# A change to a kernel

A Trainium2 kernel in raw Bass. Each change is traced through the code before it is run; then its result is given, and at the end why.

## The inputs

From the reference program:

~~~python
kernel_name = 'mk_dlrm_tower_d1_rec_r8_8a80e6'
~~~

The reference program's inputs, by name, type and shape:

~~~text
r_bottom_output: float32 [2048, 128]
ids: int32 [2048, 26]
tbl_0: float32 [12500, 128]
tbl_1: float32 [125000, 128]
tbl_2: float32 [1250, 128]
tbl_3: float32 [12500, 128]
tbl_4: float32 [1250, 128]
tbl_5: float32 [12500, 128]
tbl_6: float32 [12500, 128]
tbl_7: float32 [1250, 128]
tbl_8: float32 [1250, 128]
tbl_9: float32 [1000, 128]
tbl_10: float32 [12500, 128]
tbl_11: float32 [12500, 128]
tbl_12: float32 [1250, 128]
tbl_13: float32 [1250, 128]
tbl_14: float32 [12500, 128]
tbl_15: float32 [1250, 128]
tbl_16: float32 [12500, 128]
tbl_17: float32 [1250, 128]
tbl_18: float32 [1250, 128]
tbl_19: float32 [1250, 128]
tbl_20: float32 [1250, 128]
tbl_21: float32 [1000, 128]
tbl_22: float32 [1000, 128]
tbl_23: float32 [1250, 128]
tbl_24: float32 [1000, 128]
tbl_25: float32 [1250, 128]
W_top1: float32 [479, 512]
b_top1: float32 [512]
W_top2: float32 [512, 256]
b_top2: float32 [256]
W_top3: float32 [256, 1]
~~~

## The kernel

This version passes the check below.

~~~python
import concourse.bass as bass
from concourse import mybir
from contextlib import ExitStack
import numpy as np
P = 128
BATCH = 2048
TABLES = 26
NF = TABLES + 1
TABLE_ROWS = [12500, 125000, 1250, 12500, 1250, 12500, 12500, 1250, 1250, 1000, 12500, 12500, 1250, 1250,
              12500, 1250, 12500, 1250, 1250, 1250, 1250, 1000, 1000, 1250, 1000, 1250]
HOT = [4, 9, 21, 22, 24, 2]
GATHERED_TOO = [1, 0]
COLD = [t for t in range(TABLES) if t not in HOT]
HP = 125
CUT = [TABLE_ROWS[t] // HP for t in HOT]
PARTS = 2
NHOT, NCOLD = len(HOT), len(COLD)
GATHERED = [COLD + HOT[:k] for k in GATHERED_TOO]
PICKED = [list(range(k, NHOT)) for k in GATHERED_TOO]
LOADED = PICKED[0] + [n for n in range(NHOT) if n not in PICKED[0]]
NPICKED = sum(len(p) for p in PICKED)
ORDER = [0] + [t + 1 for t in COLD] + [t + 1 for t in HOT]
ROWS = 4
SBLK = ROWS * P
HALF = SBLK // 2
NSB = BATCH // SBLK
Q = 4
GPR = P // Q
GU = 4
UNITS = GPR // GU
NJ = NF - 1
H1, H2 = 512, 256
SLOTS = [(m, i) for m in range(NJ // 2) for i in range(2 * m + 2)]
NSLOT = len(SLOTS)
REST = NSLOT - P
REST_AT = 64
MGROUPS = [list(range(m, min(m + 4, NJ // 2))) for m in range(0, NJ // 2, 4)]
W1_PARTS = 4
FGROUPS = [[list(range(f, min(f + 4, 1 + len(g)))) for f in range(0, 1 + len(g), 4)] for g in GATHERED]
MAX_ROWS = 1 + max(len(g) for g in GATHERED)
def w1_rows():
    row = {}
    for i in range(NF):
        for j in range(i + 1, NF):
            row[(i, j)] = len(row)
    of = [[row.get(tuple(sorted((ORDER[i], ORDER[2 * m + 1 + k]))), -1) for m, i in SLOTS] for k in range(2)]
    gap = [-1] * (REST_AT - REST)
    rest = of[0][P:] + gap + of[1][P:] + gap
    return [of[0][:P], of[1][:P], rest, [len(row) + d for d in range(P)]]
def dlrm_tower(nc, bottom, ids, hot_ids, tables, w1, b1, w2, b2, w3, out):
    F32 = mybir.dt.float32
    F32R = mybir.dt.float32r
    I32 = mybir.dt.int32
    U32 = mybir.dt.uint32
    ALU = mybir.AluOpType
    ACT = mybir.ActivationFunctionType
    with ExitStack() as ctx:
        def sb(name, shape, dt=F32):
            return ctx.enter_context(nc.sbuf_tensor(name, shape, dt))
        def psum(name, shape):
            return ctx.enter_context(nc.psum_tensor(name, shape, F32))
        def sem(name):
            return ctx.enter_context(nc.semaphore(name))
        idx_all = sb("idx_all", [P, NSB, ROWS, MAX_ROWS - 1], U32)
        idx_cur = sb("idx_cur", [P, ROWS, MAX_ROWS - 1], U32)
        rows = sb("rows", [P, ROWS, MAX_ROWS, P])
        hot_hi = [sb(f"hot_hi_{n}", [HP, CUT[n], P], F32R) for n in range(NHOT)]
        hot_lo = [sb(f"hot_lo_{n}", [HP, CUT[n], P], F32R) for n in range(NHOT)]
        hot_idf = sb("hot_idf", [P, NSB, HALF], F32R)
        onehot = sb("onehot", [HP, 2, PARTS, max(CUT) // PARTS, HALF], F32R)
        rowid = {c: sb(f"rowid_{c}", [HP, c]) for c in sorted(set(CUT))}
        embT = sb("embT", [P, 2, P, 32])
        botT = sb("botT", [P, 2, HALF])
        gram = sb("gram", [P, NJ, 2 * GPR])
        zrow = sb("zrow", [P, 2 * P, Q])
        zT = sb("zT", [P, 3, HALF])
        h1T = sb("h1T", [P, H1 // P, HALF])
        h2T = sb("h2T", [P, H2 // P, HALF])
        yrow = sb("yrow", [1, HALF])
        w1_sb = sb("w1_sb", [P, W1_PARTS, H1])
        w2_sb = sb("w2_sb", [P, H1 // P, H2])
        w3_sb = sb("w3_sb", [P, H2 // P])
        b1_sb = sb("b1_sb", [P, H1 // P])
        b2_sb = sb("b2_sb", [P, H2 // P])
        ident = sb("ident", [P, P])
        identR = sb("identR", [P, P], F32R)
        perm = sb("perm", [P, 32, Q])
        def beside(tile, k):
            flat = rows[0:HP, tile, 1:, :].rearrange("p f d -> p (f d)")
            before = CUT[LOADED[k - 1]] * P if k % 2 else 0
            return flat[:, before:before + CUT[LOADED[k]] * P]
        places = [gram[:].rearrange("p j g -> p (j g)")[0:HP, 0:CUT[LOADED[0]] * P],
                  h1T[:].rearrange("p o b -> p (o b)")[0:HP, 0:CUT[LOADED[1]] * P],
                  *(beside(3 - (k - 2) // 2, k) for k in range(2, NHOT))]
        staging = {n: places[k] for k, n in enumerate(LOADED)}
        hot_int = w1_sb[0:2 * NHOT, 0:NSB * HALF // H1, :].rearrange("p c n -> p (c n)").bitcast(I32)
        featP = psum("featP", [P, 2, 4, P])
        gramP = psum("gramP", [P, 2, 512])
        idsP = psum("idsP", [P, 2, 2, HALF])
        postP = psum("postP", [P, 2, 512])
        ids_in = sem("ids_in")
        hot_ids_in = sem("hot_ids_in")
        table_in = [sem(f"table_in_{n}") for n in range(NHOT)]
        weights_in = sem("weights_in")
        hi_ready = sem("hi_ready")
        lo_ready = sem("lo_ready")
        ident_zero = sem("ident_zero")
        ident_ready = sem("ident_ready")
        rowid_ready = sem("rowid_ready")
        idf_zero = sem("idf_zero")
        consts_ready = sem("consts_ready")
        idx_ready = sem("idx_ready")
        gathers_begun = sem("gathers_begun")
        rows_in = [[sem(f"rows_in_{r}_{g}") for g in range(len(FGROUPS[r // 2]))] for r in range(ROWS)]
        bottom_in = [sem(f"bottom_in_{r}") for r in range(ROWS)]
        rows_used = [sem(f"rows_used_{r}") for r in range(ROWS)]
        onehot_ready = sem("onehot_ready")
        onehot_used = sem("onehot_used")
        ids_full = [sem(f"ids_full_{b}") for b in range(2)]
        feat_full = [sem(f"feat_full_{b}") for b in range(2)]
        feat_free = [sem(f"feat_free_{b}") for b in range(2)]
        gram_full = [sem(f"gram_full_{b}") for b in range(2)]
        gram_free = [sem(f"gram_free_{b}") for b in range(2)]
        post_full = [sem(f"post_full_{b}") for b in range(2)]
        post_free = [sem(f"post_free_{b}") for b in range(2)]
        y_stored = sem("y_stored")
        y_free = sem("y_free")
        bottom_t = bottom.rearrange("(t p) d -> t p d", p=P)
        NWEIGHTS = 5
        def start(h):
            hots = [("hot", h, n) for n in PICKED[h]]
            groups = [("rows", 2 * h, g) for g in range(len(FGROUPS[h]))]
            steps = hots[:3] + groups[:2]
            for k in range(max(len(hots) - 3, len(groups) - 2)):
                steps += hots[3 + k:4 + k] + groups[2 + k:3 + k]
            return steps
        def matrices(h):
            groups = [("rows", 2 * h + 1, g) for g in range(len(FGROUPS[h]))]
            steps = []
            for u in range(UNITS):
                steps += [("gram", 2 * h, u)] + groups[u - 1:u] * (u > 0)
            steps += groups[UNITS - 1:]
            return steps + [("gram", 2 * h + 1, u) for u in range(UNITS)]
        def tower(h):
            return ([("pairs", h, c) for c in range(len(MGROUPS))] + [("pairsT", h, 0), ("pairsT", h, 1)]
                    + [("hidden1", h, 0), ("hidden1", h, 1), ("hidden2", h, 0), ("y", h, 0)])
        BEFORE = [1, 0, 1, 0, 1, 0, 2, 0, 2, 2]
        def half(s, h, more):
            fill = start(1 - h) if h == 0 or more else []
            steps = [(s, step) for step in matrices(h)]
            for before, step in zip(BEFORE, tower(h)):
                steps += [(s + h, f) for f in fill[:before]] + [(s, step)]
                fill = fill[before:]
            return steps + [(s + h, f) for f in fill]
        FEAT = [x for h in range(2) for x in start(h) + matrices(h) if x[0] != "gram"]
        HOT_OF = [[("hot", h, n) for n in PICKED[h]] for h in range(2)]
        GRAM = [("gram", r, u) for r in range(ROWS) for u in range(UNITS)]
        IDS = [(h, v) for h in range(2) for v in range((len(PICKED[h]) + 1) // 2)]
        POST = tower(0) + tower(1)
        VECTOR_STEPS = [(kind, h, c) for h in range(2) for kind, c in
                        (("pairs", 1), ("hidden1", 0), ("hidden2", 0))]
        def used(ring, s, item):
            u = ring.index(item)
            return u % 2, s * len(ring[u % 2::2]) + u // 2
        def hot_at(h, n):
            return h * len(PICKED[0]) + PICKED[h].index(n)
        block = ctx.enter_context(nc.Block())
        @block.sync
        def _(sp):
            sp.dma_start(idx_all[:], ids.rearrange("(s r p) f -> p s r f", p=P, r=ROWS)).then_inc(ids_in, 16)
            sp.dma_start(hot_int, hot_ids).then_inc(hot_ids_in, 16)
            for r in range(ROWS):
                sp.dma_start(rows[:, r, 0, :], bottom_t[r]).then_inc(bottom_in[r], 16)
            for n in LOADED:
                sp.dma_start(staging[n], tables[HOT[n]].rearrange("(p c) d -> p (c d)", p=HP)).then_inc(table_in[n], 16)
            sp.wait_ge(lo_ready, NHOT)
            sp.dma_start(w1_sb[:], w1.rearrange("(c p) n -> p c n", p=P)).then_inc(weights_in, 16)
            sp.dma_start(w2_sb[:], w2.rearrange("(c p) n -> p c n", p=P)).then_inc(weights_in, 16)
            for dst, src in ((w3_sb, w3), (b1_sb, b1), (b2_sb, b2)):
                sp.dma_start(dst[:], src).then_inc(weights_in, 16)
            def store(s, h):
                b, n = used(POST, s, ("y", h, 0))
                sp.wait_ge(post_free[b], n + 2)
                sp.dma_start(out[:, bass.ds(s * SBLK + h * HALF, HALF)], yrow[0:1, :]).then_inc(y_stored, 16)
                sp.wait_ge(y_stored, s * 32 + (16 * h + 16))
                sp.sem_inc(y_free, 1)
            sp.sem_inc(y_free, 1)
            with sp.Fori(0, NSB - 1) as s:
                for h in range(2):
                    for r in (2 * h, 2 * h + 1):
                        sp.wait_ge(rows_used[r], s + 2)
                        sp.dma_start(rows[:, r, 0, :],
                                     bottom_t[bass.ds((s + 1) * ROWS + r, 1), :, :].rearrange("t p d -> (t p) d")
                                     ).then_inc(bottom_in[r], 16)
                    store(s, h)
            for h in range(2):
                store(NSB - 1, h)
            sp.wait_ge(y_stored, 2 * 16 * NSB)
        @block.gpsimd
        def _(pool):
            nc.gpsimd.memset(ident[:], 0.0).then_inc(ident_zero, 1)
            pool.wait_ge(ident_zero, 1)
            nc.gpsimd.affine_select(out=ident[:], in_=ident[:], compare_op=ALU.not_equal, fill=1.0, base=0,
                                    pattern=[[-1, P]], channel_multiplier=1).then_inc(ident_ready, 1)
            for c in rowid:
                nc.gpsimd.iota(rowid[c][:], [[1, c]], base=0, channel_multiplier=c,
                               allow_small_or_imprecise_dtypes=True).then_inc(rowid_ready, 1)
            pool.wait_ge(ids_in, 16)
            with pool.Fori(0, NSB) as s:
                for r in range(ROWS):
                    if r == 2:
                        pool.wait_ge(lo_ready, NHOT)
                    pool.wait_ge(rows_used[r], s + 1)
                    nc.gpsimd.tensor_copy(idx_cur[:, r, :],
                                          idx_all[:, bass.ds(s, 1), r, :].rearrange("p s f -> p (s f)")
                                          ).then_inc(idx_ready, 1)
                    pool.wait_ge(idx_ready, s * ROWS + (r + 1))
                    pool.sem_inc(gathers_begun, 1)
                    for k, t in enumerate(GATHERED[r // 2]):
                        nc.gpsimd.indirect_dma_start(
                            rows[:, r, k + 1, :], None, tables[t],
                            bass.IndirectOffsetOnAxis(ap=idx_cur[:, r, k:k + 1], axis=0),
                        ).then_inc(rows_in[r][(k + 1) // 4], 16)
        def copy(eng, dst, src):
            return nc.vector.tensor_copy(dst, src) if eng is nc.vector else nc.scalar.copy(dst, src)
        def copy_gram(eng, b, r, u):
            lo = r % 2 * GPR + GU * u
            for q in range(Q):
                last = copy(eng, gram[32 * q:32 * q + 32, :, lo:lo + GU],
                            gramP[32 * q:32 * q + 32, b, 0:GU * Q * NJ].rearrange(
                                "p (g c) -> p c g", g=GU)[:, q * NJ:(q + 1) * NJ, :])
            return last
        def copy_post(eng, b, kind, h, c):
            if kind == "pairs":
                for x, m in enumerate(MGROUPS[c]):
                    at, n = SLOTS.index((m, 0)), 2 * m + 2
                    op = copy(eng, zrow[:, at:at + n, :].rearrange("p n q -> p (n q)"),
                              postP[:, b, x * P:x * P + Q * n])
            elif kind == "pairsT":
                src = postP[:, b, :].rearrange("p (q k g) -> p k g q", q=Q, k=2)
                if c == 0:
                    op = copy(eng, zT[:, 0:2, :].rearrange("p k (g q) -> p k g q", q=Q), src)
                else:
                    dst = zT[:, 2, :].rearrange("p (g q) -> p g q", q=Q)
                    for k in range(2):
                        op = copy(eng, dst[REST_AT * k:REST_AT * (k + 1), :, :], src[0:REST_AT, k, :, :])
            elif kind == "y":
                op = copy(eng, yrow[0:1, :], postP[0:1, b, 0:HALF])
            else:
                for k in range(2):
                    o = 2 * c + k
                    dst = (h1T if kind == "hidden1" else h2T)[:, o, :]
                    bias = (b1_sb if kind == "hidden1" else b2_sb)[:, o:o + 1]
                    src = postP[:, b, k * HALF:(k + 1) * HALF]
                    if eng is nc.vector:
                        op = nc.vector.tensor_scalar(dst, src, bias, 0.0, ALU.add, ALU.max)
                    else:
                        op = nc.scalar.activation(dst, src, ACT.Relu, bias=bias)
            return op
        def on_vector(step):
            kind, x, y = step
            if kind == "gram":
                return y == UNITS - 2 if x % 2 == 0 else y % 4 == 2
            return step in VECTOR_STEPS
        @block.vector
        def _(dve):
            nc.vector.memset(embT[:, :, :, NF:32], 0.0).then_inc(consts_ready, 1)
            nc.vector.memset(zrow[:, NSLOT:, :], 0.0).then_inc(consts_ready, 1)
            nc.vector.memset(hot_idf[:].bitcast(F32), 0.0).then_inc(idf_zero, 1)
            dve.wait_ge(ident_ready, 1)
            nc.vector.tensor_copy(perm[:], ident[:].rearrange("p (q i) -> p i q", q=Q)).then_inc(consts_ready, 1)
            nc.vector.tensor_copy(identR[:], ident[:]).then_inc(consts_ready, 1)
            dve.wait_ge(hot_ids_in, 16)
            dve.wait_ge(idf_zero, 1)
            nc.vector.tensor_copy(hot_idf[0:2 * NHOT, :, :].rearrange("p s b -> p (s b)"),
                                  hot_int).then_inc(consts_ready, 1)
            dve.wait_ge(rowid_ready, len(rowid))
            def split(k, n):
                dve.wait_ge(hi_ready, k + 1)
                nc.vector.tensor_tensor(hot_lo[n][:].rearrange("p c d -> p (c d)"), staging[n],
                                        hot_hi[n][:].bitcast(F32).rearrange("p c d -> p (c d)"),
                                        ALU.subtract).then_inc(lo_ready, 1)
            def make_onehot(s, h, n, first=False):
                at = PICKED[h].index(n)
                b, k = used(IDS, s, (h, at // 2))
                if at % 2 == 0:
                    dve.wait_ge(ids_full[b], k + 1)
                if at == 0 and not first:
                    fb, fk = used(FEAT, s, ("hot", 1 - h, NHOT - 1))
                    dve.wait_ge(feat_full[fb], fk + (1 if h == 1 else 1 - len(FEAT[fb::2])))
                m = CUT[n] // PARTS
                for k in range(PARTS):
                    if at >= 2:
                        if k < PARTS - 1:
                            dve.wait_ge(onehot_used, s * NPICKED + (hot_at(h, n - 2) + 1))
                        else:
                            fb, fk = used(FEAT, s, ("hot", h, n - 2))
                            dve.wait_ge(feat_full[fb], fk + 1)
                    nc.vector.tensor_tensor(
                        onehot[:, at % 2, k, 0:m, :],
                        idsP[0:HP, b, at % 2, :].unsqueeze(1).to_broadcast([HP, m, HALF]),
                        rowid[CUT[n]][:, k * m:(k + 1) * m].unsqueeze(2).to_broadcast([HP, m, HALF]),
                        ALU.is_equal).then_inc(onehot_ready, 1)
            def run(steps):
                for s, step in steps:
                    kind, h, n = step
                    if kind == "hot" and n + 2 in PICKED[h]:
                        make_onehot(s, h, n + 2)
                    elif kind == "gram" and on_vector(step):
                        b, k = used(GRAM, s, step)
                        dve.wait_ge(gram_full[b], k + 1)
                        copy_gram(nc.vector, b, h, n).then_inc(gram_free[b], 1)
                    elif kind in ("pairs", "pairsT", "hidden1", "hidden2") and on_vector(step):
                        b, k = used(POST, s, step)
                        dve.wait_ge(post_full[b], k + 1)
                        if kind == "hidden1" or kind == "hidden2":
                            dve.wait_ge(weights_in, 16 * NWEIGHTS)
                        copy_post(nc.vector, b, *step).then_inc(post_free[b], 1)
            def superblock(s, more):
                for h in range(2):
                    if h == 0 or more:
                        for n in PICKED[1 - h][:2]:
                            make_onehot(s + h, 1 - h, n)
                    run(half(s, h, more))
            for free in (feat_free, gram_free, post_free):
                for b in range(2):
                    dve.sem_inc(free[b], 1)
            for k, n in enumerate(LOADED):
                split(k, n)
                if k < 2:
                    make_onehot(0, 0, n, first=True)
            run([(0, step) for step in start(0)])
            with dve.Fori(0, NSB - 1) as s:
                superblock(s, True)
            superblock(NSB - 1, False)
        @block.scalar
        def _(act):
            for n in LOADED:
                act.wait_ge(table_in[n], 16)
                nc.scalar.copy(hot_hi[n][:].rearrange("p c d -> p (c d)"), staging[n]).then_inc(hi_ready, 1)
            def copy_hot(s, h, n):
                b, k = used(FEAT, s, ("hot", h, n))
                act.wait_ge(feat_full[b], k + 1)
                for tile in range(2):
                    last = nc.scalar.copy(embT[:, tile, :, 1 + NCOLD + n], featP[:, b, tile, :])
                last.then_inc(feat_free[b], 1)
            def copy_rows(s, r, g):
                b, k = used(FEAT, s, ("rows", r, g))
                act.wait_ge(feat_full[b], k + 1)
                feats = FGROUPS[r // 2][g]
                if g == 0:
                    nc.scalar.copy(botT[:, r // 2, r % 2 * P:(r % 2 + 1) * P], featP[:, b, 0, :])
                nc.scalar.copy(embT[:, r % 2, :, feats[0]:feats[-1] + 1],
                     featP[:, b, 0:len(feats), :].rearrange("p f b -> p b f")).then_inc(feat_free[b], 1)
            def run(steps):
                for s, step in steps:
                    kind, x, y = step
                    if kind == "hot":
                        copy_hot(s, x, y)
                    elif kind == "rows":
                        copy_rows(s, x, y)
                    elif kind == "gram" and not on_vector(step):
                        b, k = used(GRAM, s, step)
                        act.wait_ge(gram_full[b], k + 1)
                        copy_gram(nc.scalar, b, x, y).then_inc(gram_free[b], 1)
                    elif kind != "gram" and not on_vector(step):
                        b, k = used(POST, s, step)
                        act.wait_ge(post_full[b], k + 1)
                        if kind == "y":
                            act.wait_ge(y_free, s * 2 + (x + 1))
                        elif kind in ("hidden1", "hidden2"):
                            act.wait_ge(weights_in, 16 * NWEIGHTS)
                        copy_post(nc.scalar, b, *step).then_inc(post_free[b], 1)
            def superblock(s, more):
                for h in range(2):
                    run(half(s, h, more))
            run([(0, step) for step in start(0)])
            with act.Fori(0, NSB - 1) as s:
                superblock(s, True)
            superblock(NSB - 1, False)
        @block.tensor
        def _(pe):
            for r in range(ROWS):
                pe.sem_inc(rows_used[r], 1)
            pe.wait_ge(ident_ready, 1)
            pe.wait_ge(consts_ready, 5)
            def spread_ids(s, h, v):
                b, k = used(IDS, s, (h, v))
                for at, n in enumerate(PICKED[h][2 * v:2 * v + 2]):
                    row = 2 * n + h
                    last = nc.tensor.matmul(idsP[:, b, at, :], identR[:, row:row + 1].to_broadcast([P, P]),
                                            hot_idf[:, bass.ds(s, 1), :].rearrange("p s b -> p (s b)"),
                                            start=True, stop=True)
                last.then_inc(ids_full[b], 1)
            def pick_hot(s, h, n, first=False):
                b, k = used(FEAT, s, ("hot", h, n))
                pe.wait_ge(feat_free[b], k + 1)
                if first or n not in PICKED[0]:
                    pe.wait_ge(lo_ready, LOADED.index(n) + 1)
                acc = featP[:, b, 0:2, :].rearrange("p t b -> p (t b)")
                m = CUT[n] // PARTS
                for k in range(PARTS):
                    pe.wait_ge(onehot_ready, s * (NPICKED * PARTS) + (hot_at(h, n) * PARTS + k + 1))
                    for c in range(m):
                        columns = onehot[:, PICKED[h].index(n) % 2, k, c, :]
                        first, end = k == c == 0, k == PARTS - 1 and c == m - 1
                        nc.tensor.matmul(acc, hot_hi[n][:, k * m + c, :], columns, start=first, stop=False)
                        lo = nc.tensor.matmul(acc, hot_lo[n][:, k * m + c, :], columns, start=False, stop=end)
                    if k < PARTS - 1:
                        lo.then_inc(onehot_used, 1)
                lo.then_inc(feat_full[b], 1)
            def transpose_rows(s, r, g):
                b, k = used(FEAT, s, ("rows", r, g))
                feats = FGROUPS[r // 2][g]
                if g == 0:
                    pe.wait_ge(bottom_in[r], (s + 1) * 16)
                pe.wait_ge(rows_in[r][g], (s + 1) * (16 * sum(1 for f in feats if f > 0)))
                pe.wait_ge(feat_free[b], k + 1)
                for m, f in enumerate(feats):
                    last = nc.tensor.transpose(featP[:, b, m, :], rows[:, r, f, :], ident[:])
                last.then_inc(feat_full[b], 1)
            def gram_unit(s, r, u):
                b, k = used(GRAM, s, ("gram", r, u))
                if u == 0:
                    for side in range(2):
                        its = [x for x in FEAT[side::2] if x in HOT_OF[r // 2] or x[:2] == ("rows", r)]
                        fb, fk = used(FEAT, s, its[-1])
                        pe.wait_ge(feat_free[fb], fk + 2)
                pe.wait_ge(gram_free[b], k + 1)
                for m in range(GU):
                    at = (GU * u + m) * Q
                    last = nc.tensor.matmul(gramP[:, b, m * Q * NJ:(m + 1) * Q * NJ],
                                            embT[:, r % 2, at:at + Q, :].rearrange("p b f -> p (b f)"),
                                            embT[:, r % 2, at:at + Q, 1:NF], start=True, stop=True)
                    if u == m == 0:
                        last.then_inc(rows_used[r], 1)
                last.then_inc(gram_full[b], 1)
            def tower_step(s, kind, h, c):
                b, k = used(POST, s, (kind, h, c))
                def copied(*item):
                    b, k = used(POST, s, item)
                    pe.wait_ge(post_free[b], k + 2)
                if kind == "pairs" and c == 0:
                    for u in (UNITS - 2, UNITS - 1):
                        gb, gk = used(GRAM, s, ("gram", 2 * h + 1, u))
                        pe.wait_ge(gram_free[gb], gk + 2)
                pe.wait_ge(post_free[b], k + 1)
                if kind == "pairs":
                    for x, m in enumerate(MGROUPS[c]):
                        last = nc.tensor.transpose(postP[:, b, x * P:(x + 1) * P],
                                                   gram[:, 2 * m:2 * m + 2, :].rearrange("p j g -> p (j g)"),
                                                   perm[:].rearrange("p i q -> p (i q)"))
                elif kind == "pairsT":
                    if c == 0:
                        for x in (len(MGROUPS) - 2, len(MGROUPS) - 1):
                            copied("pairs", h, x)
                    for q in range(Q):
                        last = nc.tensor.transpose(postP[:, b, q * P:(q + 1) * P], zrow[:, c * P:(c + 1) * P, q],
                                                   ident[:])
                elif kind == "hidden1":
                    for k in range(2):
                        o = 2 * c + k
                        bank = postP[:, b, k * HALF:(k + 1) * HALF]
                        col = slice(o * P, (o + 1) * P)
                        if o == 0:
                            pe.wait_ge(weights_in, 16 * NWEIGHTS)
                        nc.tensor.matmul(bank, w1_sb[:, 3, col], botT[:, h, :], start=True, stop=False)
                        for part in range(3):
                            if o == 0 and part != 1:
                                copied("pairsT", h, part // 2)
                            last = nc.tensor.matmul(bank, w1_sb[:, part, col], zT[:, part, :],
                                                    start=False, stop=part == 2)
                elif kind == "hidden2":
                    for o in range(H2 // P):
                        for k in range(H1 // P):
                            if o == 0 and k % 2 == 0:
                                copied("hidden1", h, k // 2)
                            last = nc.tensor.matmul(postP[:, b, o * HALF:(o + 1) * HALF],
                                                    w2_sb[:, k, o * P:(o + 1) * P],
                                                    h1T[:, k, :], start=k == 0, stop=k == H1 // P - 1)
                else:
                    copied("hidden2", h, 0)
                    for k in range(H2 // P):
                        last = nc.tensor.matmul(postP[0:1, b, 0:HALF], w3_sb[:, k:k + 1], h2T[:, k, :],
                                                start=k == 0, stop=k == H2 // P - 1)
                last.then_inc(post_full[b], 1)
            def run(steps, first=False):
                for s, step in steps:
                    kind, x, y = step
                    if kind == "rows":
                        transpose_rows(s, x, y)
                    elif kind == "gram":
                        gram_unit(s, x, y)
                    elif kind == "hot":
                        pick_hot(s, x, y, first)
                        picked = PICKED[x].index(y)
                        if (x, picked // 2 + 2) in IDS and picked % 2 == 1:
                            spread_ids(s, x, picked // 2 + 2)
                    else:
                        tower_step(s, *step)
            def superblock(s, more):
                for h in range(2):
                    if h == 0 or more:
                        for v in range(2):
                            spread_ids(s + h, 1 - h, v)
                    run(half(s, h, more))
            for v in range(2):
                spread_ids(0, 0, v)
            run([(0, step) for step in start(0)], first=True)
            with pe.Fori(0, NSB - 1) as s:
                superblock(s, True)
            superblock(NSB - 1, False)
def kernel(**inputs):
    import concourse.bacc as _bacc
    from concourse import mybir as _mybir
    from concourse.bass_utils import run_bass_kernel_spmd as _run
    nc = _bacc.Bacc("TRN2", target_bir_lowering=False, num_devices=1)
    arrays = {}
    def dram(name, a):
        a = np.ascontiguousarray(a)
        arrays[name] = a
        return nc.dram_tensor(name, a.shape, _mybir.dt.from_np(a.dtype), kind="ExternalInput").ap()
    def columns(name):
        return np.asarray(inputs[name]).reshape(-1, P).T
    w1 = np.asarray(inputs["W_top1"])
    zero = np.zeros((1, H1), w1.dtype)
    w1 = np.concatenate([w1[r:r + 1] if r >= 0 else zero for part in w1_rows() for r in part])
    all_ids = np.asarray(inputs["ids"])
    hot_ids = all_ids[:, HOT].reshape(NSB, 2, HALF, NHOT).transpose(3, 1, 0, 2).reshape(2 * NHOT, NSB * HALF)
    bottom = dram("bottom", inputs["r_bottom_output"])
    ids = dram("ids", np.ascontiguousarray(all_ids[:, max(GATHERED, key=len)]).view(np.uint32))
    hot = dram("hot_ids", hot_ids)
    tables = [dram(f"table_{t}", inputs[f"tbl_{t}"]) for t in range(TABLES)]
    w = [dram("w1", w1), dram("b1", columns("b_top1")), dram("w2", inputs["W_top2"]),
         dram("b2", columns("b_top2")), dram("w3", columns("W_top3"))]
    out = nc.dram_tensor("y", (1, BATCH), _mybir.dt.float32, kind="ExternalOutput").ap()
    dlrm_tower(nc, bottom, ids, hot, tables, *w, out)
    r = _run(nc, [arrays], core_ids=[0])
    return r.results[0]["y"].reshape(BATCH, 1)
~~~

## The check

Each version is built for the chip and then run in the instruction-level simulator with its race detector on. The run must end, and the outputs must be finite and agree with the reference within bounds. A version can fail by a data race, a semaphore race, a deadlock, NaN or inf, wrong values, a read of memory that it has not written, or a refusal by the build. The simulator fills memory that was never written with NaN and refuses most reads of bytes that still belong to an earlier tile.

## Change 1, to the kernel above

~~~diff
--- before.py
+++ after.py
@@ -35,6 +35,7 @@
 REST = NSLOT - P
 REST_AT = 64
 MGROUPS = [list(range(m, min(m + 4, NJ // 2))) for m in range(0, NJ // 2, 4)]
+GRAM_ROWS = (Q - 1) * 32 + NJ
 W1_PARTS = 4
 FGROUPS = [[list(range(f, min(f + 4, 1 + len(g)))) for f in range(0, 1 + len(g), 4)] for g in GATHERED]
 MAX_ROWS = 1 + max(len(g) for g in GATHERED)
@@ -144,7 +145,7 @@
         def tower(h):
             return ([("pairs", h, c) for c in range(len(MGROUPS))] + [("pairsT", h, 0), ("pairsT", h, 1)]
                     + [("hidden1", h, 0), ("hidden1", h, 1), ("hidden2", h, 0), ("y", h, 0)])
-        BEFORE = [1, 0, 1, 0, 1, 0, 2, 0, 2, 2]
+        BEFORE = [1, 0, 1, 0, 1, 0, 2, 0, 2, len(start(1))]
         def half(s, h, more):
             fill = start(1 - h) if h == 0 or more else []
             steps = [(s, step) for step in matrices(h)]
@@ -223,11 +224,12 @@
                         ).then_inc(rows_in[r][(k + 1) // 4], 16)
         def copy(eng, dst, src):
             return nc.vector.tensor_copy(dst, src) if eng is nc.vector else nc.scalar.copy(dst, src)
-        def copy_gram(eng, b, r, u):
+        def copy_gram(eng, b, r, u, part):
             lo = r % 2 * GPR + GU * u
-            for q in range(Q):
-                last = copy(eng, gram[32 * q:32 * q + 32, :, lo:lo + GU],
-                            gramP[32 * q:32 * q + 32, b, 0:GU * Q * NJ].rearrange(
+            for q in (2 * part, 2 * part + 1):
+                end = min(32 * q + 32, GRAM_ROWS)
+                last = copy(eng, gram[32 * q:end, :, lo:lo + GU],
+                            gramP[32 * q:end, b, 0:GU * Q * NJ].rearrange(
                                 "p (g c) -> p c g", g=GU)[:, q * NJ:(q + 1) * NJ, :])
             return last
         def copy_post(eng, b, kind, h, c):
@@ -258,10 +260,9 @@
                         op = nc.scalar.activation(dst, src, ACT.Relu, bias=bias)
             return op
         def on_vector(step):
-            kind, x, y = step
-            if kind == "gram":
-                return y == UNITS - 2 if x % 2 == 0 else y % 4 == 2
             return step in VECTOR_STEPS
+        def shared(r, u):
+            return r % 2 == 1 or u >= UNITS // 2
         @block.vector
         def _(dve):
             nc.vector.memset(embT[:, :, :, NF:32], 0.0).then_inc(consts_ready, 1)
@@ -280,6 +281,9 @@
                 nc.vector.tensor_tensor(hot_lo[n][:].rearrange("p c d -> p (c d)"), staging[n],
                                         hot_hi[n][:].bitcast(F32).rearrange("p c d -> p (c d)"),
                                         ALU.subtract).then_inc(lo_ready, 1)
+                if k == 0:
+                    dve.wait_ge(lo_ready, 1)
+                    nc.vector.memset(gram[(Q - 1) * 32:P, :, :], 0.0)
             def make_onehot(s, h, n, first=False):
                 at = PICKED[h].index(n)
                 b, k = used(IDS, s, (h, at // 2))
@@ -306,10 +310,10 @@
                     kind, h, n = step
                     if kind == "hot" and n + 2 in PICKED[h]:
                         make_onehot(s, h, n + 2)
-                    elif kind == "gram" and on_vector(step):
+                    elif kind == "gram" and shared(h, n):
                         b, k = used(GRAM, s, step)
                         dve.wait_ge(gram_full[b], k + 1)
-                        copy_gram(nc.vector, b, h, n).then_inc(gram_free[b], 1)
+                        copy_gram(nc.vector, b, h, n, 1).then_inc(gram_free[b], 1)
                     elif kind in ("pairs", "pairsT", "hidden1", "hidden2") and on_vector(step):
                         b, k = used(POST, s, step)
                         dve.wait_ge(post_full[b], k + 1)
@@ -322,14 +326,14 @@
                         for n in PICKED[1 - h][:2]:
                             make_onehot(s + h, 1 - h, n)
                     run(half(s, h, more))
-            for free in (feat_free, gram_free, post_free):
-                for b in range(2):
-                    dve.sem_inc(free[b], 1)
+            for b in range(2):
+                dve.sem_inc(feat_free[b], 1)
+                dve.sem_inc(gram_free[b], 2)
+                dve.sem_inc(post_free[b], 1)
             for k, n in enumerate(LOADED):
+                if n in PICKED[0]:
+                    make_onehot(0, 0, n, first=True)
                 split(k, n)
-                if k < 2:
-                    make_onehot(0, 0, n, first=True)
-            run([(0, step) for step in start(0)])
             with dve.Fori(0, NSB - 1) as s:
                 superblock(s, True)
             superblock(NSB - 1, False)
@@ -359,11 +363,13 @@
                         copy_hot(s, x, y)
                     elif kind == "rows":
                         copy_rows(s, x, y)
-                    elif kind == "gram" and not on_vector(step):
+                    elif kind == "gram":
                         b, k = used(GRAM, s, step)
                         act.wait_ge(gram_full[b], k + 1)
-                        copy_gram(nc.scalar, b, x, y).then_inc(gram_free[b], 1)
-                    elif kind != "gram" and not on_vector(step):
+                        copy_gram(nc.scalar, b, x, y, 0).then_inc(gram_free[b], 1)
+                        if not shared(x, y):
+                            copy_gram(nc.scalar, b, x, y, 1).then_inc(gram_free[b], 1)
+                    elif not on_vector(step):
                         b, k = used(POST, s, step)
                         act.wait_ge(post_full[b], k + 1)
                         if kind == "y":
@@ -426,11 +432,11 @@
                         its = [x for x in FEAT[side::2] if x in HOT_OF[r // 2] or x[:2] == ("rows", r)]
                         fb, fk = used(FEAT, s, its[-1])
                         pe.wait_ge(feat_free[fb], fk + 2)
-                pe.wait_ge(gram_free[b], k + 1)
+                pe.wait_ge(gram_free[b], 2 * k + 2)
                 for m in range(GU):
                     at = (GU * u + m) * Q
-                    last = nc.tensor.matmul(gramP[:, b, m * Q * NJ:(m + 1) * Q * NJ],
-                                            embT[:, r % 2, at:at + Q, :].rearrange("p b f -> p (b f)"),
+                    last = nc.tensor.matmul(gramP[0:GRAM_ROWS, b, m * Q * NJ:(m + 1) * Q * NJ],
+                                            embT[:, r % 2, at:at + Q, :].rearrange("p b f -> p (b f)")[:, 0:GRAM_ROWS],
                                             embT[:, r % 2, at:at + Q, 1:NF], start=True, stop=True)
                     if u == m == 0:
                         last.then_inc(rows_used[r], 1)
@@ -443,7 +449,7 @@
                 if kind == "pairs" and c == 0:
                     for u in (UNITS - 2, UNITS - 1):
                         gb, gk = used(GRAM, s, ("gram", 2 * h + 1, u))
-                        pe.wait_ge(gram_free[gb], gk + 2)
+                        pe.wait_ge(gram_free[gb], 2 * gk + 4)
                 pe.wait_ge(post_free[b], k + 1)
                 if kind == "pairs":
                     for x, m in enumerate(MGROUPS[c]):
~~~

### Trace

**Step 1. The hunks in order.**
- `GRAM_ROWS = (Q - 1) * 32 + NJ` = 96 + 26 = 122.
- `BEFORE[9]` becomes `len(start(1))`, so all remaining fill precedes `y`. This moves steps on PE and ACT.
- `copy_gram` takes `part`: quadrants 0,1 or 2,3, with the last one cut to partitions 96..121. It touches `gram` and `gramP`.
- `on_vector` loses its gram case; `shared(r, u)` is new.
- A memset of `gram[96:128]` follows the first split.
- DVE `run` copies part 1 of shared units and increments `gram_free`.
- `gram_free` starts at 2; start-up interleaves one-hots with splits, and DVE's `run(start(0))` goes.
- ACT copies part 0, and part 1 where the unit is not shared.
- PE waits `2 * k + 2`, writes `gramP[0:122]` and takes 122 stationary columns. The pairs wait becomes `2 * gk + 4`.

**Step 2. Constants.** GPR = 32, UNITS = 8 and NJ = 26. PICKED = [[1..5], [0..5]] and LOADED = [1,2,3,4,5,0]. FGROUPS has 6 groups for each half. `start(0)` has 11 steps and `start(1)` has 12. The tower has 4+2+2+1+1 = 10 steps, matching BEFORE's ten entries. The slice `fill[:12]` takes everything left, so nothing is lost or repeated.

**Step 3. Does `y` after the fill deadlock SP?** In trip s, SP waits `rows_used[0]` and `[1]` ≥ s+2, issues bottoms for s+1, then `store(s, 0)`. `start(1)` of s, now before `y(0, s)`, needs bottom r=2 of s. For s=0 that is loaded at the beginning. For s=1 it is issued in trip 0 after `store(0, 0)`, which needs only `y(0, 0)`. `start(0)` of s+1, before `y(1, s)`, needs bottom r=0 of s+1, issued in trip s before `store(s, 0)` on `rows_used[0]`, which gram (0,0) of s raised. Pool's gathers wait on the same grams. ACT's `y` waits `y_free` ≥ 2s+x+1, given by the preceding store, which waits on nothing later. In the last superblock h=1 has an empty fill. There is no cycle.

**Step 4. Does the later `y` expose a buffer?** `h2T` is rewritten by the next half's hidden2 copy, after a `post_full` that PE raises beyond `y`. The fill writes `botT[:, 1-h]`, while hidden1 reads `botT[:, h]`. `embT` writes in the fill follow feat matmuls issued after this half's grams. PE matmuls complete in program order (the Trainium skill, TensorE page), so those `feat_full` increments cover the gram reads. The order inside POST and FEAT is unchanged, so ring indices still match.

**Step 5. Start-up on DVE.** Could a one-hot wait on a split that comes after it?
- k=0: one-hot n=1 needs `ids_full` from PE's first `spread_ids`, which needs only `consts_ready` and the identity. Then split, `lo_ready` = 1, memset.
- k=1: one-hot n=2, then split, `lo_ready` = 2.
- k=2: one-hot n=3 waits `onehot_used` ≥ 1 and hot 1's `feat_full`. PE's pick of 1 asks `lo_ready` ≥ 1, which holds.
- k=3: n=4 waits on hot 2, which asks `lo_ready` ≥ 2.
- k=4: n=5 waits on hot 3 (`lo_ready` ≥ 3, `feat_free[0]` ≥ 2 from ACT's copy of hot 1). It also needs ids v=2, spread by PE after hot 2.
- k=5: n=0 is not in PICKED[0]; split only, `lo_ready` = 6.

ACT's hi copies come before its `run` and wait only on tables. PE takes hots 1, 2, 3 before any row group, so gathers do not enter. All five one-hots of half 0 are made in PE's order, so the removed `run(start(0))` drops nothing: its hot steps made only n=3,4,5. The chain advances.

**Step 6. The memset against the staging.** `staging[1]` lies in `gram[0:125]`. Its readers are ACT's hi copy, covered by `hi_ready` ≥ 1 in `split(0)`, and DVE's subtract, covered by `dve.wait_ge(lo_ready, 1)`. The DMA that wrote it finished before ACT read it. The memset has no semaphore of its own, which raises the question of what orders ACT's first write to `gram[96:122]` (r=0, u=0). ACT waits `gram_full`, and PE got there past `onehot_ready` counts that DVE raised with one-hots after the memset. The Trainium skill's PSUM page states VectorE's queue is strict FIFO, and the kernel's copies likewise signal only on the last of several. Later PE reads are covered by the same increments.

**Step 7. Partitions 122..127.** They are no longer written by a copy, but "pairs" transposes all 128 partitions of `gram`. The memset gives zeros there, covering 125..127, which staging never filled. No NaN enters the transpose. Which values vanish? q=3, feature index 26. SLOTS has i ≤ 2·12+1 = 25, and `copy_post` takes `Q * n` ≤ 104 columns, so index 26 was never used. `gramP[122:128]` is neither written nor read.

**Step 8. Operands.** The flattened `embT` slice is contiguous, 122 of 128 columns, and matches output partitions 0..121. A unit covers 416 columns, within one bank. Each matmul has `start=True` on disjoint columns and none accumulates. Copies start at 0, 32, 64, 96; the last spans 26 partitions, the same on both sides. PSUM reads go to DVE and ACT only.

**Step 9. ACT and DVE on one PSUM bank.** On shared units both read bank b of `gramP` at once. ACT takes partitions 0..63, DVE 64..121. The PSUM page says that two engines on different quadrants of one bank run clean, and collisions are per bank × quadrant. PE rewrites the bank only after both have signalled. Their `gram` destinations are disjoint partitions.

**Step 10. `gram_free` counts.** Initially 2. Use k adds two: ACT plus DVE when shared, ACT twice otherwise. PE's wait before use k is 2k+2, exactly the total possible then, so no early increment can stand in for a missing one. k=0 needs 2; k=1 needs 4; the last of 64 uses per bank (k=63) needs 128. For pairs, units 6 and 7 of r=2h+1 are the last grams issued, and 2gk+4 is again the full total. `gram_full` cannot pass a shared use before DVE frees it, so DVE skipping u<4 of even r is harmless.

**Step 11. Dispatch.** ACT tests "gram" before `not on_vector`; DVE tests `shared(h, n)` with h holding r. Even r: u=4..7 shared; odd r: all. On both engines each part is copied exactly once. Rewriting `gram` in the next half follows `gram_full`, which PE raises after its pairs reads.

**Step 12. Weighing.** No fault was found. The riskiest new access is the simultaneous ACT and DVE read of one `gramP` bank, closed by `for q in (2 * part, 2 * part + 1)`, which keeps quadrants apart, with PE's `2 * k + 2`. Next is the unsignalled memset, closed by DVE's later `onehot_ready` increments. The forecast is a pass, with slight doubt about how strictly bank sharing is judged.

Verdict before the run: it passes the check (chance of passing: 86 in 100).

### Result

The version passed the check.

## Why change 1 passed

A near version failed with a data race:

~~~text
RaceCondition: Single-core race (core 0)
WRITE(gram) without proper synchronization with prior op READ(gram) which is DVE instruction #7, but this WRITE is only synchronized with DVE instructions through #3.
Prior Instruction I-486 : DVE TensorTensor wait:S[hi_ready]>=1 out=[dt.float32r@hot_lo_1_set:[[1024, 125], [1, 1024]]] in=[dt.float32@gram_set:[[1664, 125], [1, 1024]], dt.float32@hot_hi_1_set:[[1024, 125], [1, 1024]]] op=AluOpType.subtract  update:S[lo_ready]++1
Current Instruction I-487 : DVE Memset out=[dt.float32@gram_set+159744:[[1664, 32], [1, 1664]]] mode=Const constant=0 
~~~

From that version to this one (the hunks that bear on the fault; 6 others are left out):

~~~diff
--- before.py
+++ after.py
@@ -283,4 +282,7 @@
                                         hot_hi[n][:].bitcast(F32).rearrange("p c d -> p (c d)"),
                                         ALU.subtract).then_inc(lo_ready, 1)
+                if k == 0:
+                    dve.wait_ge(lo_ready, 1)
+                    nc.vector.memset(gram[(Q - 1) * 32:P, :, :], 0.0)
             def make_onehot(s, h, n, first=False):
                 at = PICKED[h].index(n)
@@ -325,13 +327,12 @@
                             make_onehot(s + h, 1 - h, n)
                     run(half(s, h, more))
-            for free in (feat_free, gram_free, post_free):
-                for b in range(2):
-                    dve.sem_inc(free[b], 1)
+            for b in range(2):
+                dve.sem_inc(feat_free[b], 1)
+                dve.sem_inc(gram_free[b], 2)
+                dve.sem_inc(post_free[b], 1)
             for k, n in enumerate(LOADED):
+                if n in PICKED[0]:
+                    make_onehot(0, 0, n, first=True)
                 split(k, n)
-                if k==0: nc.vector.memset(gram[96:P, :, :], 0.0)
-                if k < 2:
-                    make_onehot(0, 0, n, first=True)
-            run([(0, step) for step in start(0)])
             with dve.Fori(0, NSB - 1) as s:
                 superblock(s, True)
~~~

The riskiest write is the new memset. `staging[1]` occupies partitions 0..124 of `gram`, 1024 elements each, and the first `split` reads it on DVE. `nc.vector.memset(gram[(Q - 1) * 32:P, :, :], 0.0)` overwrites partitions 96..127, so the two overlap on 96..124. `dve.wait_ge(lo_ready, 1)` orders them: `lo_ready` is raised by that subtract itself. ACT's earlier read of the same bytes is covered by `hi_ready` inside `split`.

The near version had `if k==0: nc.vector.memset(gram[96:P, :, :], 0.0)` straight after `split(k, n)`, with no wait. Its message names exactly this pair: I-486, the TensorTensor reading `gram_set`, and I-487, the Memset at `gram_set+159744`, which is 96 × 1664. The memset was synchronized only through DVE instruction #3, while the read is #7.

The deciding rule comes from the message: queue order on DVE does not by itself order a write after an earlier read. The Trainium skill measures same-engine read-after-write as unsafe. It does not measure this write-after-read, so harm on a chip is not run.

The shared bank reads hold because the parts lie in different quadrants, and PE waits `2 * k + 2`, the full total for each use.

The trace in hindsight. Step 6 decided it, pairing the subtract with `dve.wait_ge(lo_ready, 1)`; the near version's message confirms that pair. The counts recompute: 11 and 12 start steps, 416 columns, 122 partitions, 64 uses per bank and a last wait of 128. Step 6 also orders the memset before ACT's writes by queue order plus later `onehot_ready` increments, a weaker argument than the wait; the pass shows that the checker accepts it. Step 12 ranked bank sharing above the memset; the pass settles that doubt for the checker, and the PSUM page supports different quadrants on the chip.

To carry over. When a change adds a memset over a buffer that first served as staging, find the last reader of those bytes and the wait or explicit drain that covers that reader, even when both run on DVE.
